# Output-buffer hand-off between the Vector engine and the store DMAs: one free-credit semaphore per half of `out_sb`, seeded by GpSimd

A Trainium2 kernel in raw Bass, reviewed for correctness before it was run.

## The reference

~~~python
import numpy as np
import jax
import jax.numpy as jnp
def _softmax(x, axis=-1):
    return jax.nn.softmax(x, axis=axis)
def _gelu(x):
    return jax.nn.gelu(x, approximate=True)
def _silu(x):
    return jax.nn.silu(x)
def _sigmoid(x):
    return jax.nn.sigmoid(x)
def _layernorm(x, axis=-1, eps=1e-05):
    m = jnp.mean(x, axis=axis, keepdims=True)
    v = jnp.var(x, axis=axis, keepdims=True)
    return (x - m) / jnp.sqrt(v + eps)
def _scatter_add(tgt, idx, src, axis=0):
    return tgt.at[idx].add(src)
def _segment_sum(src, seg, n):
    return jax.ops.segment_sum(src, seg, n)
kernel_name = 'mk_xattn_seq_d1_seqx_r4_1eb0af'
def setup_inputs(seed: int=0):
    np.random.seed(seed)
    _w = jnp.asarray
    def _rec_inputs():
        import jax
        import jax.numpy as jnp
        _rk = jax.random.key(seed)
        x = -0.0001548 + 1 * jax.random.normal(jax.random.fold_in(_rk, 1), (16, 128, 320), jnp.float32)
        _lenS = 128 - jax.random.randint(jax.random.fold_in(_rk, 7), (16,), 0, max(1, 128 // 4) + 1, jnp.int32)
        _lenS2 = 128 - jax.random.randint(jax.random.fold_in(_rk, 8), (16,), 0, max(1, 128 // 4) + 1, jnp.int32)
        _ctx_768P = jax.random.normal(jax.random.fold_in(_rk, 11), (16, 16, 192), jnp.float32)
        _ctx_768c = jax.random.dirichlet(jax.random.fold_in(_rk, 511), 0.3 * jnp.ones((16,), jnp.float32), (16, 128))
        _ctx_768t = jnp.einsum('bsk,bkd->bsd', _ctx_768c, _ctx_768P)
        _ctx_768t = _ctx_768t * jax.lax.rsqrt(jnp.mean(jnp.square(_ctx_768t)) + 1e-12) * 0.953939
        ctx_768 = 0.00141353 + 0.998943 * (_ctx_768t + 0.3 * jax.random.normal(jax.random.fold_in(_rk, 611), (16, 128, 192), jnp.float32))
        return (x, ctx_768)
    x, ctx_768 = _rec_inputs()
    def _L0_xattn_setup():
        import jax, jax.numpy as jnp
        import numpy as np
        HEADS = 8
        NUM_TOKENS = 4
        CROSS_ATTENTION_DIM = 192
        def _mha(q, k, v, heads=HEADS):
            B, Sq, H = q.shape
            Sk = k.shape[1]
            d = H // heads
            qh = q.reshape(B, Sq, heads, d).transpose(0, 2, 1, 3)
            kh = k.reshape(B, Sk, heads, d).transpose(0, 2, 1, 3)
            vh = v.reshape(B, Sk, heads, d).transpose(0, 2, 1, 3)
            scores = jnp.einsum('bhqd,bhkd->bhqk', qh, kh) * jnp.asarray(d, q.dtype) ** (-0.5)
            probs = jax.nn.softmax(scores, axis=-1)
            out = jnp.einsum('bhqk,bhkd->bhqd', probs, vh)
            return out.transpose(0, 2, 1, 3).reshape(B, Sq, H)
        key = jax.random.key(seed)
        ks = jax.random.split(key, 10)
        B, S, H, CAD, T = (4, 256, 320, CROSS_ATTENTION_DIM, NUM_TOKENS)
        sc = 0.02
        return {'hidden_states': jax.random.normal(ks[0], (B, S, H), jnp.float32), 'encoder_hidden_states': jax.random.normal(ks[1], (B, 77 + T, CAD), jnp.float32), 'Wq': jax.random.normal(ks[2], (H, H), jnp.float32) * sc, 'Wk': jax.random.normal(ks[3], (CAD, H), jnp.float32) * sc, 'Wv': jax.random.normal(ks[4], (CAD, H), jnp.float32) * sc, 'Wq_ca': jax.random.normal(ks[5], (T, H), jnp.float32) * sc, 'Wk_ca': jax.random.normal(ks[6], (CAD, H), jnp.float32) * sc, 'Wv_ca': jax.random.normal(ks[7], (CAD, H), jnp.float32) * sc, 'Wout': jax.random.normal(ks[8], (H, H), jnp.float32) * sc, 'b_out': jnp.zeros((H,), jnp.float32)}
    _L0_xattn_all = _L0_xattn_setup()
    _L0_xattn_in = {k: v for k, v in _L0_xattn_all.items() if k in ('Wq', 'Wk', 'Wv', 'Wq_ca', 'Wk_ca', 'Wv_ca', 'Wout', 'b_out')}
    del _L0_xattn_all
    return {'x': x, 'ctx_768': ctx_768, 'L0_xattn_Wq': _L0_xattn_in['Wq'], 'L0_xattn_Wk': _L0_xattn_in['Wk'], 'L0_xattn_Wv': _L0_xattn_in['Wv'], 'L0_xattn_Wq_ca': _L0_xattn_in['Wq_ca'], 'L0_xattn_Wk_ca': _L0_xattn_in['Wk_ca'], 'L0_xattn_Wv_ca': _L0_xattn_in['Wv_ca'], 'L0_xattn_Wout': _L0_xattn_in['Wout'], 'L0_xattn_b_out': _L0_xattn_in['b_out']}
def reference(x, ctx_768, L0_xattn_Wq, L0_xattn_Wk, L0_xattn_Wv, L0_xattn_Wq_ca, L0_xattn_Wk_ca, L0_xattn_Wv_ca, L0_xattn_Wout, L0_xattn_b_out):
    import jax
    import jax.numpy as jnp
    def _L0_xattn_ref(hidden_states, encoder_hidden_states, Wq, Wk, Wv, Wq_ca, Wk_ca, Wv_ca, Wout, b_out):
        import jax, jax.numpy as jnp
        import numpy as np
        HEADS = 8
        NUM_TOKENS = 4
        CROSS_ATTENTION_DIM = 192
        def _mha(q, k, v, heads=HEADS):
            B, Sq, H = q.shape
            Sk = k.shape[1]
            d = H // heads
            qh = q.reshape(B, Sq, heads, d).transpose(0, 2, 1, 3)
            kh = k.reshape(B, Sk, heads, d).transpose(0, 2, 1, 3)
            vh = v.reshape(B, Sk, heads, d).transpose(0, 2, 1, 3)
            scores = jnp.einsum('bhqd,bhkd->bhqk', qh, kh) * jnp.asarray(d, q.dtype) ** (-0.5)
            probs = jax.nn.softmax(scores, axis=-1)
            out = jnp.einsum('bhqk,bhkd->bhqd', probs, vh)
            return out.transpose(0, 2, 1, 3).reshape(B, Sq, H)
        residual = hidden_states
        unet_size = residual.shape[1]
        end_pos = encoder_hidden_states.shape[1] - NUM_TOKENS
        enc = encoder_hidden_states[:, :end_pos, :]
        ca = encoder_hidden_states[:, end_pos:, :]
        query = hidden_states @ Wq
        keyt = enc @ Wk
        valt = enc @ Wv
        hs = _mha(query, keyt, valt)
        ca_q1 = jnp.einsum('btc,th->bch', ca, Wq_ca)
        indices = np.linspace(0, CROSS_ATTENTION_DIM - 1, unet_size).astype(np.int64)
        ca_q1 = ca_q1[:, indices, :]
        ca_hs1 = _mha(ca_q1, residual, residual)
        ca_q2 = ca_hs1 @ Wq
        ca_k2 = ca @ Wk_ca
        ca_v2 = ca @ Wv_ca
        ca_hs2 = _mha(ca_q2, ca_k2, ca_v2)
        out = hs + ca_hs2
        out = out @ Wout + b_out
        out = out + residual
        return out
    x = _L0_xattn_ref(x, ctx_768, L0_xattn_Wq, L0_xattn_Wk, L0_xattn_Wv, L0_xattn_Wq_ca, L0_xattn_Wk_ca, L0_xattn_Wv_ca, L0_xattn_Wout, L0_xattn_b_out)
    return x
_drawn_inputs = setup_inputs
def setup_inputs(seed=0):
    import zlib
    import numpy as np
    out = dict(_drawn_inputs(seed))
    spreads = {'L0_xattn_b_out': (0.0, 0.1)}
    factors = {'L0_xattn_Wq': 8.0, 'L0_xattn_Wk': 8.0, 'L0_xattn_Wq_ca': 35.944, 'L0_xattn_Wk_ca': 8.0}
    for name, (base, spread) in spreads.items():
        noise = np.random.default_rng([zlib.crc32(name.encode()), seed]).standard_normal(out[name].shape)
        drawn = base * np.exp(spread * noise) if base else spread * noise
        out[name] = jnp.asarray(drawn.astype(out[name].dtype))
    for name, factor in factors.items():
        out[name] = (out[name] * factor).astype(out[name].dtype)
    return out
~~~

## The kernel before

This version passed the check below.

Parts that the change does not touch are left out, as marked.

~~~python
from contextlib import ExitStack
import concourse.bass as bass
from concourse import mybir
F32 = mybir.dt.float32
F32R = mybir.dt.float32r
BF16 = mybir.dt.bfloat16
U32 = mybir.dt.uint32
ACT = mybir.ActivationFunctionType
ALU = mybir.AluOpType
AX = mybir.AxisListType
B, S, HID = 16, 128, 320
CAD, T = 192, 4
HEADS = 8
D = HID // HEADS
SCALE = float(D) ** -0.5
KEYS = S - T
PAIRS = B // 2
KC = 3 * D
NC = 3
PAD = KC * NC
CC = CAD // 2
HT = HEADS * T
QC = 6 * D
QW = HID + HT
Q_CHUNKS = [slice(0, KC), slice(KC, QC), slice(QC, QW)]
KL = QW - QC
M_PART = [0, 0, 0, 1, 1, 2]
CA_PART = [0, 1, 2, 0, 1, 0]
class At:
    def __init__(self, j, a, b, kind):
        self.j, self.a, self.b, self.kind = j, a, b, kind
        self.par = b % 2
    def lin(self, per, off=0):
        if self.a == 0:
            return per * self.b + off
# ... lines 36 to 42 left out
class Ring:
    def __init__(self, prologue, first, mid, last, epilogue):
        self.lists = dict(prologue=prologue, first=first, mid=mid, last=last, epilogue=epilogue)
    def no(self, at, name):
# ... lines 47 to 50 left out
        if at == "epilogue":
            k = n["prologue"] + n["first"] + (PAIRS - 2) * n["mid"] + n["last"]
            k += self.lists["epilogue"].index(name)
            return k, k % 2
# ... lines 55 to 58 left out
        k += n["prologue"] + n["first"] - n["mid"]
        return at.lin(n["mid"], k), (n["mid"] * at.b + k) % 2
LATE_A = [["k2T", "WqT0", "WqT2"], ["G1"], ["VW0"], ["VW2", "CA1"]]
LATE_D = [["caT", "v2T", "WqT1"], ["G0", "G2"], ["VW1"], ["VW3"]]
# ... lines 63 to 72 left out
LATE_ORDER = ["caT", "k2T", "v2T", "WqT0", "WqT1", "WqT2", "G0", "G1", "G2",
              "VW0", "VW1", "VW2", "VW3", "CA1"]
RING_A = Ring(["caQ", "WcaT", "xT01", "xT2", "QM", "MT", "QT01", "V0", "V1"],
              of_a(1, 0, 1), of_a(0, 1, 1), of_a(0, 1, 0), ["P3T", "hsT0", "hsT1"])
RING_D = Ring(["ctxT", "KT2", "KT01", "CA0", "MsT"],
              of_d(1, 0, 1), of_d(0, 1, 1), of_d(0, 1, 0), ["out0", "out1"])
def attention(nc, x, ctx, Wq, Wk, Wv, Wq_ca, Wk_ca, Wv_ca, Wout, b_out, out):
    with ExitStack() as stack:
        def sb(name, shape, dt=F32):
            return stack.enter_context(nc.sbuf_tensor(name, shape, dt))
        def ps(name, dt=F32):
            return stack.enter_context(nc.psum_tensor(name, [128, 512], dt))
        def sem(name):
            return stack.enter_context(nc.semaphore(name))
# ... lines 87 to 95 left out
        wv_r = [sb(f"wv_r{i}", [CC, 2, HID], F32R) for i in range(2)]
        wout_r = [sb(f"wout_r{i}", [KC, NC, HID], F32R) for i in range(2)]
        bias = sb("bias", [128, HID])
        ident = sb("ident", [128, 128])
        ident16 = sb("ident16", [128, 128], BF16)
        zeros = sb("zeros", [128, 2 * 2 * S])
        last_mask = sb("last_mask", [KL, 2])
        hmask = sb("hmask", [KC, NC, HEADS, T])
        ca_all = sb("ca_all", [B * T, CAD])
        ca_sel = sb("ca_sel", [B * T, S])
        caT = sb("caT", [CC, 2, B * T])
        caQ = sb("caQ", [S, B * T])
        ca_rest = sb("ca_rest", [S, B * T])
        ca_parts = sb("ca_parts", [S, 2, B * T], BF16)
        ca_stack = sb("ca_stack", [S, B, 4, 32], BF16)
        ca_rows = sb("ca_rows", [128, B, 4, S], BF16)
        wca_t = sb("wca_t", [KC, NC, T])
        wqT = sb("wqT", [KC, NC, PAD])
        k2_blocks = sb("k2_blocks", [KC, NC, B, 3 * T])
        v2_blocks = sb("v2_blocks", [KC, NC, B, HT])
        g = sb("g", [KC, NC, B, HT])
        vw = sb("vw", [128, B // 4, HID])
        x_sb = sb("x_sb", [S, 2, 2, PAD])
        ctx_sb = sb("ctx_sb", [S, 2, 2, CAD])
        xb = sb("xb", [S, 2, 2, HID])
        xT = sb("xT", [KC, NC, 2 * S])
        ctxT = sb("ctxT", [CC, 2, 2 * S])
        xT_r = [sb(f"xT_r{i}", [KC, NC, 2 * S], F32R) for i in range(2)]
        ctxT_r = [sb(f"ctxT_r{i}", [CC, 2, 2 * S], F32R) for i in range(2)]
        qT = sb("qT", [KC, 2, NC, 2 * S])
        k_blocks = sb("k_blocks", [KC, 2, NC, 3, 2, KEYS])
        v_sb = sb("v_sb", [S, 2, 2, HID])
        m = sb("m", [S, 2 * HT])
        m_rest = sb("m_rest", [S, 2 * HT])
        m_parts = sb("m_parts", [S, 2, 2 * HT], BF16)
        m_stack = sb("m_stack", [S, 2, HEADS, 32], BF16)
        m_rows = sb("m_rows", [128, 2, 2, S], BF16)
        neg_max = sb("neg_max", [S, HEADS])
        probs = sb("probs", [S, HEADS, S])
        sums = sb("sums", [S, 2, HEADS])
        recip = sb("recip", [S, 2, HEADS])
        probsT = sb("probsT", [S, HEADS, S])
        hs = sb("hs", [S, 4, PAD])
        hs1T = sb("hs1T", [KC, 2, NC, S])
        hsT = sb("hsT", [KC, 2, NC, S])
        hsT_r = [sb(f"hsT_r{i}", [KC, 2, NC, S], F32R) for i in range(2)]
        max3 = sb("max3", [S, 2 * HEADS])
        less3 = sb("less3", [S, 2 * HEADS, T])
        exp3 = sb("exp3", [S, 2 * HEADS, T])
        sum3 = sb("sum3", [S, 2, 2 * HEADS])
        probs3 = sb("probs3", [S, 2, 2, 4, HT])
        probs3T = sb("probs3T", [128, 2, S])
        out_sb = sb("out_sb", [S, 2, HID])
        scores = [ps("scores0"), ps("scores1")]
        turned = [ps("turned0"), ps("turned1")]
        bank_a = [ps("bank_a0"), ps("bank_a1")]
        bank_d = [ps("bank_d0"), ps("bank_d1")]
        loaded_wqca = sem("loaded_wqca")
        loaded_ca = sem("loaded_ca")
        loaded_wq = sem("loaded_wq")
        loaded_wca = sem("loaded_wca")
        loaded_wout = sem("loaded_wout")
        loaded_wkv = sem("loaded_wkv")
        loaded_bias = sem("loaded_bias")
        loaded_x = [sem("loaded_x0"), sem("loaded_x1")]
        loaded_ctx = [sem("loaded_ctx0"), sem("loaded_ctx1")]
        stored = [sem("stored0"), sem("stored1")]
        zeroed = sem("zeroed")
        made = sem("made")
        ca_zeroed = sem("ca_zeroed")
        ca_split = sem("ca_split")
        w_high = sem("w_high")
        w_low = sem("w_low")
        ctx_split = sem("ctx_split")
        x_split = sem("x_split")
        hs_split = sem("hs_split")
        m_step = sem("m_step")
        xb_made = sem("xb_made")
        ca_picked = sem("ca_picked")
        wca_copied = sem("wca_copied")
        a_filled = sem("a_filled")
        a_drained = sem("a_drained")
        d_filled = sem("d_filled")
        d_drained = sem("d_drained")
        scored = sem("scored")
        maxed = sem("maxed")
        exped = sem("exped")
        turned_full = sem("turned_full")
        turned_out = sem("turned_out")
        inverted = sem("inverted")
        max3_made = sem("max3_made")
        exp3_made = sem("exp3_made")
        sum3_made = sem("sum3_made")
        inv3_made = sem("inv3_made")
        probs3_made = sem("probs3_made")
        def g_out(engine, scaled, src, r):
            for c in range(NC):
                heads = 3 if c < 2 else 2
                last = scaled(g[:, r, :, 3 * T * c:3 * T * c + heads * T],
                              src[0:KC, c * B * 3 * T:c * B * 3 * T + B * heads * T]
                                  .rearrange("p (b n) -> p b n", b=B), SCALE)
            return last
        def ca_rows_out(copy, src, n):
            for j in range(4):
                last = copy(ca_rows[32 * j:32 * j + 32, 8 * n:8 * n + 8, j, :],
                            src[32 * j:32 * j + 32, :].bitcast(BF16)
                                .rearrange("p (b q) -> p b q", b=8))
            return last
        block = stack.enter_context(nc.Block())
        def pairs(engine, body):
            body(At(0, 0, 0, "first"))
            with engine.Fori(0, (PAIRS - 2) // 2) as j:
                body(At(j, 2, 1, "mid"))
                body(At(j, 2, 2, "mid"))
            body(At(0, 0, PAIRS - 1, "last"))
        def unit(at, k):
            return at.lin(4, k)
        @block.sync
        def _(sp):
            def load_pair(row, par):
                sp.dma_start(x_sb[:, par, :, 0:HID], x[bass.ds(row, 2)].rearrange("b s h -> s b h")) \
                    .then_inc(loaded_x[par], 16)
                sp.dma_start(ctx_sb[:, par, :, :], ctx[bass.ds(row, 2)].rearrange("b s h -> s b h")) \
                    .then_inc(loaded_ctx[par], 16)
            def store(b, row):
                sp.dma_start(out[bass.ds(row, 1)].rearrange("b s h -> (b s) h"), out_sb[:, b, :]) \
                    .then_inc(stored[b], 16)
            load_pair(0, 0)
            sp.dma_start(ca_all[:, 0:CAD], ctx[:, KEYS:S, :]).then_inc(loaded_ca, 16)
            sp.dma_start(wq_ca[:, 0:HID], Wq_ca).then_inc(loaded_wqca, 16)
            sp.dma_start(bias[:, :], b_out.partition_broadcast(128)).then_inc(loaded_bias, 16)
            for w2, w2_sb in ((Wk_ca, wk_ca), (Wv_ca, wv_ca)):
                sp.dma_start(w2_sb[:, :, 0:HID], w2.rearrange("(c p) n -> p c n", p=CC)) \
                    .then_inc(loaded_wca, 16)
            load_pair(2, 1)
            sp.wait_ge(zeroed, 2)
            sp.dma_start(wout[:, 0:2, :], Wout[0:2 * KC, :].rearrange("(c p) n -> p c n", p=KC)) \
                .then_inc(loaded_wout, 16)
            sp.dma_start(wout[0:HID - 2 * KC, 2, :], Wout[2 * KC:HID, :]).then_inc(loaded_wout, 16)
            def fixed(value):
                return value if isinstance(value, int) else sp.snap(value)
            def body(at):
                loads = at.kind != "last" and not (at.a == 0 and at.b + 2 >= PAIRS)
                if at.kind != "first":
                    before = [fixed(at.lin(2, b - 2)) for b in range(2)]
                    out_made = [fixed(RING_D.no(at, f"out{b}")[0] + 1) for b in range(2)]
                if loads:
                    ahead = fixed(at.lin(2, 4))
                    x_used = fixed(RING_D.no(at, "PV1")[0] + 1)
                if at.kind != "first":
                    for b in range(2):
                        sp.wait_ge(d_drained, out_made[b])
                        store(b, before[b])
                if loads:
                    sp.wait_ge(d_filled, x_used)
                    load_pair(ahead, at.par)
            body(At(0, 0, 0, "first"))
            with sp.Fori(0, (PAIRS - 2) // 2 - 1) as j:
                body(At(j, 2, 1, "mid"))
                body(At(j, 2, 2, "mid"))
            body(At(0, 0, PAIRS - 3, "mid"))
            body(At(0, 0, PAIRS - 2, "mid"))
            body(At(0, 0, PAIRS - 1, "last"))
            for b in range(2):
                sp.wait_ge(d_drained, RING_D.no("epilogue", f"out{b}")[0] + 1)
                store(b, B - 2 + b)
            for b in range(2):
                sp.wait_ge(stored[b], 16 * PAIRS)
        @block.gpsimd
        def _(pool):
            gp = nc.gpsimd
            gp.memset(wq[:, 2, :], 0.0).then_inc(zeroed, 1)
            gp.memset(wout[:, 2, :], 0.0).then_inc(zeroed, 1)
            gp.memset(wk[:, :, QC:QC + HT], 0.0).then_inc(zeroed, 1)
            gp.memset(wq_ca[:, HID:PAD], 0.0).then_inc(zeroed, 1)
            gp.memset(x_sb[:, :, :, HID:PAD], 0.0).then_inc(zeroed, 1)
            gp.memset(ident[:], 0.0).then_inc(made, 1)
            pool.wait_ge(made, 1)
            gp.affine_select(out=ident[:], in_=ident[:], compare_op=ALU.not_equal, fill=1.0, base=0,
                             pattern=[[-1, 128]], channel_multiplier=1).then_inc(made, 1)
            gp.memset(hmask[:], 1.0).then_inc(made, 1)
            pool.wait_ge(made, 3)
            gp.affine_select(out=hmask[:], in_=hmask[:], compare_op=ALU.is_ge, fill=0.0, base=0,
                             pattern=[[KC, NC], [-D, HEADS], [0, T]], channel_multiplier=1) \
                .then_inc(made, 1)
            pool.wait_ge(made, 4)
            gp.affine_select(out=hmask[:], in_=hmask[:], compare_op=ALU.is_ge, fill=0.0, base=D - 1,
                             pattern=[[-KC, NC], [D, HEADS], [0, T]], channel_multiplier=-1) \
                .then_inc(made, 1)
            gp.memset(zeros[:], 0.0).then_inc(made, 1)
            gp.memset(last_mask[:], 1.0).then_inc(made, 1)
            pool.wait_ge(made, 7)
            gp.affine_select(out=last_mask[:], in_=last_mask[:], compare_op=ALU.is_ge, fill=0.0,
                             base=-HT, pattern=[[-D, 2]], channel_multiplier=1).then_inc(made, 1)
            pool.wait_ge(made, 8)
            gp.affine_select(out=last_mask[:], in_=last_mask[:], compare_op=ALU.is_ge, fill=0.0,
                             base=HT + D - 1, pattern=[[D, 2]], channel_multiplier=-1) \
                .then_inc(made, 1)
            gp.memset(m_stack[:, :, :, T * len(M_PART):], 0.0).then_inc(made, 1)
            gp.tensor_copy(ident16[:], ident[:]).then_inc(made, 1)
            for t in (hs[:, :, HID:PAD], wk_ca[:, :, HID:PAD], wv_ca[:, :, HID:PAD], probs3[:]):
                gp.memset(t, 0.0).then_inc(made, 1)
            def split(src, rest, parts, base, done):
                gp.tensor_tensor(parts[:, 0, :], src, zeros[:, 0:2 * HT], ALU.add).then_inc(done, 1)
                pool.wait_ge(done, base + 1)
                gp.tensor_tensor(rest[:, :], src, parts[:, 0, :], ALU.subtract).then_inc(done, 1)
                pool.wait_ge(done, base + 2)
                gp.tensor_tensor(parts[:, 1, :], rest[:, :], zeros[:, 0:2 * HT], ALU.add) \
                    .then_inc(done, 1)
                pool.wait_ge(done, base + 3)
            def split_r(src, parts, base, done):
                rows, n = src.shape[0], src.shape[1]
                gp.tensor_tensor(parts[0], src, zeros[0:rows, 0:n], ALU.add).then_inc(done, 1)
                pool.wait_ge(done, base + 1)
                gp.tensor_tensor(parts[1], src, parts[0], ALU.subtract).then_inc(done, 1)
            def split_front(at):
                n = (lambda per: 0) if at == "prologue" else (lambda per: at.lin(per, per))
                pool.wait_ge(d_drained, RING_D.no(at, "ctxT")[0] + 1)
                split_r(ctxT[:].rearrange("p c n -> p (c n)"),
                        [t[:].rearrange("p c n -> p (c n)") for t in ctxT_r], n(2), ctx_split)
                for i, (piece, c) in enumerate((("xT01", slice(0, 2)), ("xT2", slice(2, 3)))):
                    pool.wait_ge(a_drained, RING_A.no(at, piece)[0] + 1)
                    split_r(xT[:, c].rearrange("p c n -> p (c n)"),
                            [t[:, c].rearrange("p c n -> p (c n)") for t in xT_r],
                            n(4) + 2 * i, x_split)
            def stack_m(at):
                if at == "prologue":
                    base, filled = 0, RING_A.no(at, "MT")[0]
                else:
                    base, filled = at.lin(9, 9), RING_A.no(at, "MT")[0]
                pool.wait_ge(a_drained, filled + 1)
                split(m[:, :], m_rest, m_parts, base, m_step)
                for slot, part in sorted(enumerate(M_PART), key=lambda sp: -sp[1]):
                    dst = m_stack[:, :, :, T * slot:T * slot + T].rearrange("k b h t -> k (b h) t")
                    src = (m_rest[:, :] if part == 2 else m_parts[:, part, :]) \
                        .rearrange("k (bh t) -> k bh t", t=T)
                    if part == 2:
                        less = m_parts[:, 1, :].rearrange("k (bh t) -> k bh t", t=T)
                        gp.tensor_tensor(dst, src, less, ALU.subtract).then_inc(m_step, 1)
                    else:
                        gp.tensor_copy(dst, src).then_inc(m_step, 1)
            def add_bias(par):
                for b in range(2):
                    gp.tensor_tensor(xb[:, par, b, :], x_sb[:, par, b, 0:HID], bias[:, :],
                                     ALU.add).then_inc(xb_made, 1)
            split_front("prologue")
            pool.wait_ge(loaded_bias, 16)
            pool.wait_ge(loaded_x[0], 16)
            add_bias(0)
            stack_m("prologue")
            def body(at):
                if at.kind == "last":
                    return
                split_front(at)
                if at.kind != "first":
                    pool.wait_ge(d_drained, RING_D.no(at, "out1")[0] + 1)
                pool.wait_ge(loaded_x[1 - at.par], at.next().half(16, 16))
                add_bias(1 - at.par)
                stack_m(at)
            pairs(pool, body)
        @block.scalar
        def _(act):
            def copy(dst, src, scale=1.0):
                return nc.scalar.activation(dst, src, ACT.Copy, scale=scale)
            def piece(at, name):
                n, bank = RING_A.no(at, name)
                act.wait_ge(a_filled, n + 1)
# ... lines 363 to 384 left out
            def late(at, step):
                for name in LATE_A[step]:
                    src = piece(at, name)
                    if name[:3] == "WqT":
                        c = int(name[3])
                        rows = KC if c < 2 else HID - 2 * KC
                        ins = copy(wqT[0:rows, c, :], src[0:rows, 0:PAD])
# ... lines 392 to 401 left out
                    else:
                        ins = copy(vw[:, int(name[2]), :], src[:, 0:HID])
                    ins.then_inc(a_drained, 1)
                if step == 0:
                    act.wait_ge(loaded_wout, 32)
                    high(wout_r, wout, 3)
            def front(at, name):
# ... lines 409 to 422 left out
                else:
                    ins = copy(v_sb[0:KEYS, par, int(name[1]), :], src[0:KEYS, 0:HID])
                ins.then_inc(a_drained, 1)
            def turn_out(at, name, dst):
# ... lines 427 to 454 left out
            def body(at):
                more, first = at.kind != "last", at.kind == "first"
                if not first:
                    end_work(at)
                exps(unit(at, 1), 1, S)
# ... lines 460 to 487 left out
        def _(dve):
# ... lines 489 to 491 left out
            def piece(at, name):
                n, bank = RING_D.no(at, name)
                dve.wait_ge(d_filled, n + 1)
                return bank_d[bank]
            dve.wait_ge(loaded_ca, 16)
            v.tensor_copy(ca_sel[:, :].rearrange("r (n two) -> r n two", two=2),
                          ca_all[:, :].rearrange("r (n three) -> r n three", three=3)[:, :, 0:2]) \
                .then_inc(ca_picked, 1)
            dve.wait_ge(ca_picked, 1)
            v.tensor_copy(ca_sel[:, S - 1:S], ca_all[:, CAD - 1:CAD]).then_inc(ca_picked, 1)
            v.memset(ca_rows[:].bitcast(U32), 0).then_inc(ca_zeroed, 1)
            v.memset(ca_stack[:, :, :, T * len(CA_PART):], 0.0).then_inc(ca_zeroed, 1)
            dve.wait_ge(made, 5)
            dve.wait_ge(loaded_wq, 64)
            dve.wait_ge(a_drained, RING_A.no("prologue", "WcaT")[0] + 1)
            v.tensor_tensor(wq[:, :, QC:QC + HT].rearrange("p c (h t) -> p c h t", h=HEADS),
                            wca_t[:].unsqueeze(2).broadcast_to([KC, NC, HEADS, T]),
                            hmask[:], ALU.mult).then_inc(wca_copied, 1)
            def low(dst, src, n):
                dve.wait_ge(w_high, n + 1)
                v.tensor_tensor(dst[1][:], src[:], dst[0][:], ALU.subtract).then_inc(w_low, 1)
            def stack_ca():
                def steps_done(n):
                    dve.wait_ge(ca_split, n)
                v.tensor_copy(ca_parts[:, 0, :], caQ[:, :]).then_inc(ca_split, 1)
                steps_done(1)
# ... lines 518 to 531 left out
            def late(at, step):
                for name in LATE_D[step]:
# ... lines 534 to 546 left out
                                hmask[:, c].unsqueeze(1).broadcast_to([KC, B, HEADS, T]), ALU.mult)
                    elif name[0] == "G":
                        ins = g_out(dve, lambda o, i, s: v.tensor_scalar(o, i, s, None, ALU.mult),
                                    src, int(name[1]))
                    else:
                        ins = copy(vw[:, int(name[2]), :], src[:, 0:HID])
                    ins.then_inc(d_drained, 1)
                if step == 0:
                    low(wout_r, wout, 3)
            def front(at, name):
                par = 0 if at == "prologue" else 1 - at.par
                src = piece(at, name)
                if name == "ctxT":
                    ins = copy(ctxT[:, :, :], src[0:CC, :].rearrange("p (c n) -> p c n", c=2))
                elif name == "KT01":
                    for j in range(3):
                        for c in range(2):
                            ins = v.tensor_scalar(
                                k_blocks[:, par, c, j],
                                src[0:KC, c * 2 * KEYS:(c + 1) * 2 * KEYS]
                                    .rearrange("p (b k) -> p b k", b=2),
                                hmask[:, 0, j, 0:1], None, ALU.mult)
                elif name == "KT2":
                    for j in range(2):
                        ins = v.tensor_scalar(
                            k_blocks[0:KL, par, 2, j],
                            src[0:KL, 0:2 * KEYS].rearrange("p (b k) -> p b k", b=2),
                            last_mask[:, j:j + 1], None, ALU.mult)
                else:
                    ins = copy(m_rows[:, :, :, :],
                               src[:, 0:2 * S].bitcast(BF16)
                                   .rearrange("p (b g n) -> p b g n", b=2, g=2))
                ins.then_inc(d_drained, 1)
            def maxima(n, keys):
                for half in range(2):
                    dve.wait_ge(scored, n * 2 + (half + 1))
                    v.tensor_reduce(neg_max[:, 4 * half:4 * half + 4],
                                    scores[half][:, 0:4 * keys].rearrange("q (h k) -> q h k", h=4),
                                    AX.X, ALU.max, negate=True).then_inc(maxed, 1)
            def turned_copy(n, keys):
                for half in range(2):
                    dve.wait_ge(turned_full, n * 2 + (half + 1))
                    copy(probsT[0:keys, 4 * half:4 * half + 4, :],
                         turned[half][0:keys, :].rearrange("k (h q) -> k h q", h=4)) \
                        .then_inc(turned_out, 1)
            def norm(at, k):
                n = unit(at, k)
                dve.wait_ge(exped, n * 2 + 2)
                v.reciprocal(recip[:, k % 2, :], sums[:, k % 2, :]).then_inc(inverted, 1)
                src = piece(at, f"PV{k}")
                dve.wait_ge(inverted, n + 1)
                v.tensor_tensor(hs[:, k, 0:HID].rearrange("q (h d) -> q h d", h=HEADS),
                                src[:, 0:HID].rearrange("q (h d) -> q h d", h=HEADS),
                                recip[:, k % 2, :].unsqueeze(2).broadcast_to([S, HEADS, D]),
                                ALU.mult).then_inc(d_drained, 1)
            def split_hidden(at, b):
                base = 4 * (PAIRS - 1) if at == "epilogue" else at.lin(4, -4)
                dve.wait_ge(a_drained, RING_A.no(at, f"hsT{b}")[0] + 1)
                copy(hsT_r[0][:, b], hsT[:, b]).then_inc(hs_split, 1)
                dve.wait_ge(hs_split, base + (2 * b + 1))
                v.tensor_tensor(hsT_r[1][:, b], hsT[:, b], hsT_r[0][:, b], ALU.subtract) \
                    .then_inc(hs_split, 1)
            def finish(at, b, par):
                src = piece(at, f"out{b}")
                if at == "epilogue":
                    dve.wait_ge(xb_made, B)
                    dve.wait_ge(stored[b], 16 * (PAIRS - 1))
                else:
                    dve.wait_ge(xb_made, at.lin(2))
                    if not (at.a == 0 and at.b == 1):
                        waits = at.lin(16, -16)
                        if not isinstance(waits, int) or waits > 0:
                            dve.wait_ge(stored[b], waits)
                v.tensor_tensor(out_sb[:, b, :], src[:, 0:HID], xb[:, par, b, :], ALU.add) \
                    .then_inc(d_drained, 1)
            front("prologue", "ctxT")
            low(wk_r, wk, 0)
            low(wq_r, wq, 1)
            dve.wait_ge(a_drained, RING_A.no("prologue", "caQ")[0] + 1)
            dve.wait_ge(ca_zeroed, 2)
            stack_ca()
            front("prologue", "KT2")
            low(wv_r, wv, 2)
            front("prologue", "KT01")
            src = piece("prologue", "CA0")
            ca_rows_out(copy, src, 0).then_inc(d_drained, 1)
            front("prologue", "MsT")
            maxima(0, S)
            def body(at):
                more, first = at.kind != "last", at.kind == "first"
                turned_copy(unit(at, 0), S)
                maxima(unit(at, 1), S)
                if more:
                    front(at, "ctxT")
                if first:
                    late(at, 0)
                else:
                    split_hidden(at, 0)
                    split_hidden(at, 1)
                    finish(at, 0, 1 - at.par)
                norm(at, 0)
                turned_copy(unit(at, 1), S)
                maxima(unit(at, 2), KEYS)
                if first:
                    late(at, 1)
                else:
                    finish(at, 1, 1 - at.par)
                if more:
                    front(at, "KT2")
                norm(at, 1)
                turned_copy(unit(at, 2), KEYS)
                maxima(unit(at, 3), KEYS)
                if more:
                    front(at, "KT01")
                if first:
                    late(at, 2)
                if more:
                    front(at, "MsT")
                norm(at, 2)
                turned_copy(unit(at, 3), KEYS)
                if more:
                    maxima(unit(at, 4), S)
                if first:
                    late(at, 3)
                src = piece(at, "sc3")[:, 0:2 * HT].rearrange("q (h t) -> q h t", t=T)
                v.tensor_reduce(max3[:], src, AX.X, ALU.max).then_inc(max3_made, 1)
                dve.wait_ge(max3_made, at.lin(1, 1))
                v.tensor_tensor(less3[:], src,
                                max3[:].unsqueeze(2).broadcast_to([S, 2 * HEADS, T]),
                                ALU.subtract).then_inc(d_drained, 1)
                dve.wait_ge(exp3_made, at.lin(1, 1))
                v.tensor_reduce(sum3[:, 0, :], exp3[:], AX.X, ALU.add).then_inc(sum3_made, 1)
                dve.wait_ge(sum3_made, at.lin(1, 1))
                v.reciprocal(sum3[:, 1, :], sum3[:, 0, :]).then_inc(inv3_made, 1)
                dve.wait_ge(inv3_made, at.lin(1, 1))
                for b in range(2):
                    v.tensor_tensor(
                        probs3[:, at.par, b, 2 * at.par + b].rearrange("q (h t) -> q h t", t=T),
                        exp3[:, HEADS * b:HEADS * (b + 1)],
# ... lines 686 to 688 left out
                norm(at, 3)
            pairs(dve, body)
            for b in range(2):
                split_hidden("epilogue", b)
            for b in range(2):
                finish("epilogue", b, (PAIRS - 1) % 2)
        @block.tensor
        def _(pe):
            mm = nc.tensor.matmul
            def fill_a(at, name):
                n, bank = RING_A.no(at, name)
                if not (isinstance(n, int) and n < 2):
                    pe.wait_ge(a_drained, n - 1)
                return bank_a[bank]
            def fill_d(at, name):
                n, bank = RING_D.no(at, name)
                if not (isinstance(n, int) and n < 2):
                    pe.wait_ge(d_drained, n - 1)
                return bank_d[bank]
# ... lines 708 to 713 left out
            def three(dst, stationary, moving, first=True, last=True):
                for i, (a, b) in enumerate(((0, 0), (0, 1), (1, 0))):
                    ins = mm(dst, stationary(a), moving(b), start=first and i == 0,
                             stop=last and i == 2)
                return ins
            def late(at, step):
                for name in sorted(LATE_A[step] + LATE_D[step], key=LATE_ORDER.index):
# ... lines 721 to 726 left out
                    elif name[:3] == "WqT":
                        c = int(name[3])
                        n, col = (KC, c * KC) if c < 2 else (HID - 2 * KC, QC + HT)
                        for r in range(NC):
# ... lines 731 to 740 left out
                    elif name[0] == "G":
                        got_a(at, "WqT2")
                        got_d(at, "WqT1")
                        r = int(name[1])
                        for c in range(NC):
                            rows, heads = (KC, 3) if c < 2 else (HID - 2 * KC, 2)
# ... lines 747 to 750 left out
                    elif name[:2] == "VW":
                        pe.wait_ge(loaded_wout, 32)
                        got_d(at, "v2T")
                        n = int(name[2])
                        for c in range(NC):
                            last = mm(dst[:, 0:HID],
# ... lines 757 to 766 left out
            def front(at, name):
                par = 0 if at == "prologue" else 1 - at.par
                seen = 16 if at == "prologue" else at.next().half(16, 16)
                split = (lambda per: per) if at == "prologue" else (lambda per: at.lin(per, 2 * per))
                a = name in RING_A.lists["prologue"]
                dst = (fill_a if a else fill_d)(at, name)
# ... lines 773 to 810 left out
                elif name in ("V0", "V1"):
                    b = int(name[1])
                    for r in range(2):
                        last = three(dst[0:KEYS, 0:HID],
# ... lines 815 to 825 left out
            def channel_scores(n, at, b):
                row = at.lin(2, b)
                for half in range(2):
                    for k in range(4):
# ... lines 830 to 866 left out
            def turn_probs3(at, par):
                dst = fill_a(at, "P3T")
                pe.wait_ge(probs3_made, 2 * PAIRS if at == "epilogue" else at.lin(2))
                for b in range(2):
                    last = turn(dst[:, b * S:(b + 1) * S],
                                probs3[:, par, b].rearrange("q j n -> q (j n)"), S)
                last.then_inc(a_filled, 1)
            def project(at, b, group):
                dst = fill_d(at, f"out{b}")
                got_a(at, "P3T")
                mm(dst[:, 0:HID], probs3T[:, b, :],
                   vw[:, bass.ds(group, 1), :].rearrange("p g n -> p (g n)"),
                   start=True, stop=False)
                base = 4 * (PAIRS - 1) if at == "epilogue" else at.lin(4, -4)
                pe.wait_ge(hs_split, base + (2 * b + 2))
                for c in range(NC):
# ... lines 883 to 916 left out
            def body(at):
# ... lines 918 to 921 left out
                if more:
                    front(at, "ctxT")
                if not first:
                    turn_probs3(at, 1 - at.par)
                    prev = RING_D.no(at, of_d(0, 1, more)[0])[0] - 1
# ... lines 927 to 970 left out
                for b in range(2):
                    for c in range(NC):
                        last = mm(dst[:, b * HT:(b + 1) * HT], hs1T[:, b, c, :],
                                  g[:, c, bass.ds(at.lin(2, b), 1), :].rearrange("p b n -> p (b n)"),
                                  start=c == 0, stop=c == NC - 1)
                last.then_inc(d_filled, 1)
# ... lines 977 to 980 left out
            pairs(pe, body)
            turn_probs3("epilogue", (PAIRS - 1) % 2)
            turn_hidden("epilogue", "hsT0", 2, RING_D.no("epilogue", "out0")[0] - 1)
            turn_hidden("epilogue", "hsT1", 3, RING_D.no("epilogue", "out0")[0] - 1)
            for b in range(2):
                project("epilogue", b, (PAIRS - 1) // 2)
_INS = ['x', 'ctx_768', 'L0_xattn_Wq', 'L0_xattn_Wk', 'L0_xattn_Wv', 'L0_xattn_Wq_ca', 'L0_xattn_Wk_ca',
        'L0_xattn_Wv_ca', 'L0_xattn_Wout', 'L0_xattn_b_out']
def kernel(**inputs):
# ... lines 990 to 995 left out
    for name in _INS:
        a = np.ascontiguousarray(inputs[name])
        arrays[f"in_{name}"] = a
        args.append(nc.dram_tensor(f"in_{name}", a.shape, mb.dt.from_np(a.dtype), kind="ExternalInput").ap())
    args.append(nc.dram_tensor("out_0", (B, S, HID), mb.dt.float32, kind="ExternalOutput").ap())
# ... lines 1001 to 1004 left out
~~~

## The change

The change replaces the `stored` semaphores with `out_free`, which counts how often each half of `out_sb` has become free. GpSimd gives the first credit of 16 during its setup memsets, and each finished store gives another 16. The wait in `finish` then follows one formula for every pair, and the special case for the first use of the buffer goes away. The epilogue wait and the final wait each move up by one credit.

~~~diff
--- before.py
+++ after.py
@@ -158,9 +158,9 @@
         loaded_wkv = sem("loaded_wkv")
         loaded_bias = sem("loaded_bias")
         loaded_x = [sem("loaded_x0"), sem("loaded_x1")]
         loaded_ctx = [sem("loaded_ctx0"), sem("loaded_ctx1")]
-        stored = [sem("stored0"), sem("stored1")]
+        out_free = [sem("out_free0"), sem("out_free1")]
         zeroed = sem("zeroed")
         made = sem("made")
         ca_zeroed = sem("ca_zeroed")
         ca_split = sem("ca_split")
@@ -218,9 +218,9 @@
                 sp.dma_start(ctx_sb[:, par, :, :], ctx[bass.ds(row, 2)].rearrange("b s h -> s b h")) \
                     .then_inc(loaded_ctx[par], 16)
             def store(b, row):
                 sp.dma_start(out[bass.ds(row, 1)].rearrange("b s h -> (b s) h"), out_sb[:, b, :]) \
-                    .then_inc(stored[b], 16)
+                    .then_inc(out_free[b], 16)
             load_pair(0, 0)
             sp.dma_start(ca_all[:, 0:CAD], ctx[:, KEYS:S, :]).then_inc(loaded_ca, 16)
             sp.dma_start(wq_ca[:, 0:HID], Wq_ca).then_inc(loaded_wqca, 16)
             sp.dma_start(bias[:, :], b_out.partition_broadcast(128)).then_inc(loaded_bias, 16)
@@ -259,9 +259,9 @@
             for b in range(2):
                 sp.wait_ge(d_drained, RING_D.no("epilogue", f"out{b}")[0] + 1)
                 store(b, B - 2 + b)
             for b in range(2):
-                sp.wait_ge(stored[b], 16 * PAIRS)
+                sp.wait_ge(out_free[b], 16 * (PAIRS + 1))
         @block.gpsimd
         def _(pool):
             gp = nc.gpsimd
             gp.memset(wq[:, 2, :], 0.0).then_inc(zeroed, 1)
@@ -292,8 +292,10 @@
                              base=HT + D - 1, pattern=[[D, 2]], channel_multiplier=-1) \
                 .then_inc(made, 1)
             gp.memset(m_stack[:, :, :, T * len(M_PART):], 0.0).then_inc(made, 1)
             gp.tensor_copy(ident16[:], ident[:]).then_inc(made, 1)
+            for b in range(2):
+                gp.memset(out_sb[:, b, 0:2], 0.0).then_inc(out_free[b], 16)
             for t in (hs[:, :, HID:PAD], wk_ca[:, :, HID:PAD], wv_ca[:, :, HID:PAD], probs3[:]):
                 gp.memset(t, 0.0).then_inc(made, 1)
             def split(src, rest, parts, base, done):
                 gp.tensor_tensor(parts[:, 0, :], src, zeros[:, 0:2 * HT], ALU.add).then_inc(done, 1)
@@ -609,15 +611,12 @@
             def finish(at, b, par):
                 src = piece(at, f"out{b}")
                 if at == "epilogue":
                     dve.wait_ge(xb_made, B)
-                    dve.wait_ge(stored[b], 16 * (PAIRS - 1))
+                    dve.wait_ge(out_free[b], 16 * PAIRS)
                 else:
                     dve.wait_ge(xb_made, at.lin(2))
-                    if not (at.a == 0 and at.b == 1):
-                        waits = at.lin(16, -16)
-                        if not isinstance(waits, int) or waits > 0:
-                            dve.wait_ge(stored[b], waits)
+                    dve.wait_ge(out_free[b], at.lin(16))
                 v.tensor_tensor(out_sb[:, b, :], src[:, 0:HID], xb[:, par, b, :], ALU.add) \
                     .then_inc(d_drained, 1)
             front("prologue", "ctxT")
             low(wk_r, wk, 0)
~~~

## The check

The check is the build for the chip, then a run in the instruction-level simulator with its race detector on. The run must end, and the outputs must be finite and agree with the reference within bounds. The ways it can end:

A. it passes
B. a data race: two accesses to the same memory (SBUF, PSUM or DRAM) that nothing orders, a PSUM bank conflict among them
C. a semaphore race: a wait that different increments can meet, or an increment or clear that is not ordered with a wait and can change what the wait sees
D. deadlock or hang: instructions wait on each other for ever, whether the build finds the cycle, the simulator stops, or the run times out
E. NaN or inf turns up in an output or on the way
F. wrong values: finite, but they differ from the reference by more than the check allows
G. a read of memory that was never written or still holds another tile's data, or an access out of bounds
H. the build refuses the kernel: no space, an operand or instruction that the hardware rules do not allow, or a check of the builder such as low-precision accumulation
I. the chip stops the program with an error

## The review, before the run

**Counts.** `PAIRS` is 8. `finish` is skipped in the first body. It runs for pair index p = 1 to 7 and once more in the epilogue, for each b.

- The credit before any store is 16, from `gp.memset(out_sb[:, b, 0:2], 0.0).then_inc(out_free[b], 16)`.
- At p, `dve.wait_ge(out_free[b], at.lin(16))` asks for 16p. By then p-1 stores can have been issued, so the most available is 16 + 16(p-1) = 16p. The wait is met exactly when the previous store has landed.
- Inside the Vector loop, j = 0..2 with b = 1, 2 gives 32j+16 and 32j+32, which is 16 to 96. The last body asks for 112.
- The epilogue asks for `16 * PAIRS` = 128, which is the seed plus seven stores.
- The final wait `16 * (PAIRS + 1)` = 144 is the seed plus eight stores. The sync engine issues seven in its bodies p = 1..7 and one in the epilogue.

No wait is too low, so `out_sb` is not overwritten while a store still reads it. None is too high, so nothing hangs on the count.

**Data order on `out_sb`.**
- The GpSimd memset writes two columns of each half. The first Vector write overlaps them, but it comes after a wait for 16 that only that memset can meet. This closes the new write-after-write pair. The old shortcut of no wait at p = 1 would have left it open, and that shortcut is gone.
- The store reads after `sp.wait_ge(d_drained, out_made[b])`, which follows the Vector write.
- The next Vector write follows the store's full increment.

**Two sources on one semaphore.** This deserves the least trust. Every other semaphore visible here has one kind of source, while `out_free` takes increments from a GpSimd instruction and from DMAs.

- The first store is issued only after the Vector engine has drained `out0` or `out1`. That drain lies behind the wait for 16, so the GpSimd increment happens before any DMA increment.
- Store p+1 likewise lies behind the wait that consumed store p. At most one increment per semaphore is outstanding, so partial DMA counts cannot mix and no wait can be met by a different set of increments.
- The two halves use separate semaphores.

**Tool rules.** The Trainium skill's DMA: Bandwidth & Descriptors page advises a dedicated DMA semaphore that is zero at its first DMA use, waited on in multiples of 16. Here it holds 16 at that time, and a compute instruction adds 16 rather than 1. All thresholds remain multiples of 16. A strict builder or detector might object, but no shown line gives such a check.

**Deadlock.** Before the seed, GpSimd waits only on `made`, which it increments itself. The seed is therefore always reached, and no cycle with the Vector engine forms. The sync engine's waits before the first store are unchanged.

**Other checks.**
- The `made` and `zeroed` totals and order are unchanged, because the new memsets increment only `out_free`. Existing thresholds keep their meaning.
- All visible uses of `stored` are renamed: `store`, the final wait and `finish`.
- `at.lin(16)` in the loop is a register expression of the same kind as the old `at.lin(16, -16)`.
- The memset is an fp32 [128, 2] SBUF write, the same kind of instruction as the neighbouring ones, with no PSUM involved.
- The full 320 columns of `out_sb[:, b, :]` are rewritten by the add before each store, so the zeros never reach the output. Numerics are unchanged.
- PSUM banks and ring numbering are untouched.

Chances: A 68%, B 4%, C 12%, D 4%, E 1%, F 1%, G 1%, H 8%, I 1%.

Forecast: A

## The result

The version passed the check.

## Why

The change holds because each half of `out_sb` has one credit. The Vector engine must see that credit before it writes, and only that write lets the next store be issued.

**Counts.** `PAIRS` is 8. The sync engine's `body` stores nothing in its first call. It then stores once per half in seven bodies (two loop trips of two bodies each, then three written out), and once more per half after them. With the seed, each semaphore ends at 16 + 8·16 = 144, which is `sp.wait_ge(out_free[b], 16 * (PAIRS + 1))`. In `finish` for pair p the wait is `dve.wait_ge(out_free[b], at.lin(16))`, so 16p. The seed and the p-1 earlier stores supply exactly that, from 16 at p = 1 to 112 at p = 7. The epilogue asks for 128: the seed and seven stores. The loop values assume that `lin` is linear in the trip; part of it is left out above.

**New write against first use.** `gp.memset(out_sb[:, b, 0:2], 0.0).then_inc(out_free[b], 16)` overlaps the first add into `out_sb[:, b, :]`. At p = 1 no store has been issued, so only this memset can bring the semaphore to 16. The wait therefore orders the two writes. With the offset left at `at.lin(16, -16)`, that wait would ask for 0 and order nothing. The order of the two writes would then rest on indirect waits such as the one for `xb_made`, whose increments come from later GpSimd instructions; that was not run.

**Store against next write.** The old offsets would also have been one store too low at every later pair. For instance, 16 at p = 2 would be met by the seed alone while the first store may still be reading. The same slip in the epilogue, a wait left at `16 * (PAIRS - 1)`, would let the last add overwrite data that the seventh store may still read.

**Two kinds of source on one semaphore.** The first store waits with `sp.wait_ge(d_drained, out_made[b])`. That increment comes from the add, which stands behind the wait for 16. So the seed comes before any DMA increment, and each store comes after the wait that used up the previous one. A wait at 16p can be met by one set of increments only. Partial DMA increments cannot mix, since at most one store per semaphore is in flight.

**No cycle.** In GpSimd's order the seed stands after waits on `made` only, up to `pool.wait_ge(made, 8)`, and GpSimd itself supplies those increments. The seed comes before `split_front("prologue")`, the first place where that engine waits on `d_drained`. A seed of 1 in place of 16 would have stopped the kernel at p = 1: the wait for 16 would need a store that needs the add behind that wait (not run).

**Values.** The add writes all 320 columns before each store, so the two zeroed columns never reach the output. The memset matters only for its increment.

The pass shows that the build and the race detector accepted a GpSimd increment of 16 beside DMA increments in this ordered use. It does not show whether they would report the same mixture with increments left unordered. The slips above are derived from the code and were not run.

## On a chip

The skill's DMA page asks for a dedicated semaphore that is 0 at its first DMA use, and here `out_free` holds 16 by then, put there by a GpSimd instruction that adds 16. How a chip treats that start value and that step was not run. The ordering argument itself rests on the code: only one increment per semaphore is outstanding at a time.

## The review in hindsight

The forecast was right. The deciding step was the one under "Two sources on one semaphore": it followed the first store back through the `d_drained` wait to the add and its wait for 16, and concluded that at most one increment is outstanding. That closed the semaphore race, the likeliest way to fail, and the counts closed the overwrite and the hang.

One remark is loose. The review speaks of "the old shortcut of no wait at p = 1". Pair 1 is `At(j, 2, 1, "mid")`, so `at.a` is 2 and the test `at.a == 0 and at.b == 1` does not skip it. The old code most likely emitted a wait whose value is 0 on the first trip. The effect on that semaphore is the same, an empty wait. The remark also leaves out the `xb_made` wait in `finish`, which is met by later GpSimd instructions, so "would have left it open" is stronger than what was worked out.

## What to carry to other kernels

When a semaphore is seeded with a starting credit, raise every wait on it by that credit: in the loop, in the epilogue and at the end of the run. Count the total against the increments of all trips. Where a compute instruction and DMAs increment the same semaphore, show that each wait can be met by one set of increments only, as here, where at most one increment is outstanding, because the skill's DMA page says that two DMAs in flight on one semaphore can fill each other's count. If the seeding instruction writes the buffer itself, check that the first real write waits for it. Seeding a DMA's semaphore departs from the skill's DMA page, which asks that it is 0 at its first DMA use; here, for stores issued by the sync engine, the build and the simulator accepted it; no chip run did.
